# Same-engine ordering of the Vector engine's reused buffers in the FFN pipeline: the hidden chunk write `h_chunk` and its callers

A Trainium2 kernel in raw Bass, reviewed for correctness before it was run.

## The reference

~~~python
import numpy as np
import jax
import jax.numpy as jnp
def _softmax(x, axis=-1):
    return jax.nn.softmax(x, axis=axis)
def _gelu(x):
    return jax.nn.gelu(x, approximate=True)
def _silu(x):
    return jax.nn.silu(x)
def _sigmoid(x):
    return jax.nn.sigmoid(x)
def _layernorm(x, axis=-1, eps=1e-05):
    m = jnp.mean(x, axis=axis, keepdims=True)
    v = jnp.var(x, axis=axis, keepdims=True)
    return (x - m) / jnp.sqrt(v + eps)
def _scatter_add(tgt, idx, src, axis=0):
    return tgt.at[idx].add(src)
def _segment_sum(src, seg, n):
    return jax.ops.segment_sum(src, seg, n)
kernel_name = 'mk_decoder_preln_d1_seqx_r4_a886c4'
def setup_inputs(seed: int=0):
    np.random.seed(seed)
    _w = jnp.asarray
    def _rec_inputs():
        import jax
        import jax.numpy as jnp
        _rk = jax.random.key(seed)
        x = 7.22e-05 + 1 * jax.random.normal(jax.random.fold_in(_rk, 1), (4, 1024, 256), jnp.float32)
        _lenS = 1024 - jax.random.randint(jax.random.fold_in(_rk, 7), (4,), 0, max(1, 1024 // 4) + 1, jnp.int32)
        _lenS2 = 77 - jax.random.randint(jax.random.fold_in(_rk, 8), (4,), 0, max(1, 77 // 4) + 1, jnp.int32)
        _ctx_1024P = jax.random.normal(jax.random.fold_in(_rk, 11), (4, 16, 256), jnp.float32)
        _ctx_1024c = jax.random.dirichlet(jax.random.fold_in(_rk, 511), 0.3 * jnp.ones((16,), jnp.float32), (4, 77))
        _ctx_1024t = jnp.einsum('bsk,bkd->bsd', _ctx_1024c, _ctx_1024P)
        _ctx_1024t = _ctx_1024t * jax.lax.rsqrt(jnp.mean(jnp.square(_ctx_1024t)) + 1e-12) * 0.953939
        ctx_1024 = 0.00191187 + 0.999416 * (_ctx_1024t + 0.3 * jax.random.normal(jax.random.fold_in(_rk, 611), (4, 77, 256), jnp.float32))
        return (x, ctx_1024)
    x, ctx_1024 = _rec_inputs()
    def _L0_attn_setup():
        import jax, jax.numpy as jnp
        import numpy as np
        B, T, D, R = (4, 512, 256, 64)
        key = jax.random.key(seed)
        ks = jax.random.split(key, 13)
        x = jax.random.normal(ks[0], (B, T, D), jnp.float32)
        WQ = jax.random.normal(ks[1], (D, D), jnp.float32) * 0.02
        WK = jax.random.normal(ks[2], (D, D), jnp.float32) * 0.02
        WO = jax.random.normal(ks[3], (D, D), jnp.float32) * 0.02
        Winv = jnp.eye(D, dtype=jnp.float32) + 0.01 * jax.random.normal(ks[4], (D, D), jnp.float32)
        U_b = jax.random.normal(ks[5], (D, R), jnp.float32) * 0.02
        V_b = jax.random.normal(ks[6], (D, R), jnp.float32) * 0.02
        W_b = jax.random.normal(ks[7], (D, R), jnp.float32) * 0.02
        bias_b = jnp.zeros((D,), jnp.float32)
        U_t = jax.random.normal(ks[8], (D, R), jnp.float32) * 0.02
        V_t = jax.random.normal(ks[9], (D, R), jnp.float32) * 0.02
        W_t = jax.random.normal(ks[10], (D, R), jnp.float32) * 0.02
        X_t = jax.random.normal(ks[11], (D, R), jnp.float32) * 0.02
        bias_t = jnp.zeros((D,), jnp.float32)
        alpha_bi = jnp.float32(0.5)
        alpha_tri = jnp.float32(0.5)
        return {'x': x, 'WQ': WQ, 'WK': WK, 'WO': WO, 'Winv': Winv, 'U_b': U_b, 'V_b': V_b, 'W_b': W_b, 'bias_b': bias_b, 'U_t': U_t, 'V_t': V_t, 'W_t': W_t, 'X_t': X_t, 'bias_t': bias_t, 'alpha_bi': alpha_bi, 'alpha_tri': alpha_tri}
    _L0_attn_all = _L0_attn_setup()
    _L0_attn_in = {k: v for k, v in _L0_attn_all.items() if k in ('WQ', 'WK', 'WO', 'Winv', 'U_b', 'V_b', 'W_b', 'bias_b', 'U_t', 'V_t', 'W_t', 'X_t', 'bias_t', 'alpha_bi', 'alpha_tri')}
    del _L0_attn_all
    def _L0_xattn_setup():
        import jax, jax.numpy as jnp
        import numpy as np
        EPS = 1e-06
        def _rmsnorm(x, w, eps=EPS):
            x32 = x.astype(jnp.float32)
            var = jnp.mean(x32 * x32, axis=-1, keepdims=True)
            return (x32 * jax.lax.rsqrt(var + eps)).astype(x.dtype) * w
        key = jax.random.key(seed)
        ks = jax.random.split(key, 6)
        B, S, K, H = (4, 512, 64, 256)
        return {'hidden_states': jax.random.normal(ks[0], (B, S, H), jnp.float32), 'memory_state': jax.random.normal(ks[1], (B, K, H), jnp.float32), 'q_w': jax.random.normal(ks[2], (H, H), jnp.float32) * (1.0 / np.sqrt(H)), 'k_w': jax.random.normal(ks[3], (H, H), jnp.float32) * (1.0 / np.sqrt(H)), 'norm_w': jnp.ones((H,), jnp.float32), 'gate_w': jax.random.normal(ks[4], (H, H), jnp.float32) * 0.02, 'gate_b': jnp.zeros((H,), jnp.float32)}
    _L0_xattn_all = _L0_xattn_setup()
    _L0_xattn_in = {k: v for k, v in _L0_xattn_all.items() if k in ('q_w', 'k_w', 'norm_w', 'gate_w', 'gate_b')}
    del _L0_xattn_all
    def _L0_ffn_setup():
        import jax, jax.numpy as jnp
        import numpy as np
        BLOCK = 16
        _GRID = jnp.array([0.0, 0.5, 1.0, 1.5, 2.0, 3.0, 4.0, 6.0], dtype=jnp.float32)
        _MID = jnp.array([0.25, 0.75, 1.25, 1.75, 2.5, 3.5, 5.0], dtype=jnp.float32)
        def fp4_quant_dequant(x):
            shape = x.shape
            xb = x.reshape(shape[:-1] + (shape[-1] // BLOCK, BLOCK))
            scale = jnp.max(jnp.abs(xb), axis=-1, keepdims=True) / 6.0
            scale = jnp.maximum(scale, jnp.float32(1e-12))
            xn = xb / scale
            idx = jnp.searchsorted(_MID, jnp.abs(xn))
            q = _GRID[idx] * jnp.sign(xn) * scale
            return q.reshape(shape)
        def fp4_linear(x, w):
            xq = fp4_quant_dequant(x)
            wq = fp4_quant_dequant(w)
            return jnp.einsum('bsk,nk->bsn', xq, wq)
        key = jax.random.key(seed)
        k1, k2, k3, k4 = jax.random.split(key, 4)
        H, I = (256, 704)
        x = jax.random.normal(k1, (4, 1024, H), dtype=jnp.float32)
        w_gate = jax.random.normal(k2, (I, H), dtype=jnp.float32) * 0.02
        w_up = jax.random.normal(k3, (I, H), dtype=jnp.float32) * 0.02
        w_down = jax.random.normal(k4, (H, I), dtype=jnp.float32) * 0.02
        return {'x': x, 'w_gate': w_gate, 'w_up': w_up, 'w_down': w_down}
    _L0_ffn_all = _L0_ffn_setup()
    _L0_ffn_in = {k: v for k, v in _L0_ffn_all.items() if k in ('w_gate', 'w_up', 'w_down')}
    del _L0_ffn_all
    return {'x': x, 'ctx_1024': ctx_1024, 'L0_attn_WQ': _L0_attn_in['WQ'], 'L0_attn_WK': _L0_attn_in['WK'], 'L0_attn_WO': _L0_attn_in['WO'], 'L0_attn_Winv': _L0_attn_in['Winv'], 'L0_attn_U_b': _L0_attn_in['U_b'], 'L0_attn_V_b': _L0_attn_in['V_b'], 'L0_attn_W_b': _L0_attn_in['W_b'], 'L0_attn_bias_b': _L0_attn_in['bias_b'], 'L0_attn_U_t': _L0_attn_in['U_t'], 'L0_attn_V_t': _L0_attn_in['V_t'], 'L0_attn_W_t': _L0_attn_in['W_t'], 'L0_attn_X_t': _L0_attn_in['X_t'], 'L0_attn_bias_t': _L0_attn_in['bias_t'], 'L0_attn_alpha_bi': _L0_attn_in['alpha_bi'], 'L0_attn_alpha_tri': _L0_attn_in['alpha_tri'], 'L0_xattn_q_w': _L0_xattn_in['q_w'], 'L0_xattn_k_w': _L0_xattn_in['k_w'], 'L0_xattn_norm_w': _L0_xattn_in['norm_w'], 'L0_xattn_gate_w': _L0_xattn_in['gate_w'], 'L0_xattn_gate_b': _L0_xattn_in['gate_b'], 'L0_ffn_w_gate': _L0_ffn_in['w_gate'], 'L0_ffn_w_up': _L0_ffn_in['w_up'], 'L0_ffn_w_down': _L0_ffn_in['w_down']}
def reference(x, ctx_1024, L0_attn_WQ, L0_attn_WK, L0_attn_WO, L0_attn_Winv, L0_attn_U_b, L0_attn_V_b, L0_attn_W_b, L0_attn_bias_b, L0_attn_U_t, L0_attn_V_t, L0_attn_W_t, L0_attn_X_t, L0_attn_bias_t, L0_attn_alpha_bi, L0_attn_alpha_tri, L0_xattn_q_w, L0_xattn_k_w, L0_xattn_norm_w, L0_xattn_gate_w, L0_xattn_gate_b, L0_ffn_w_gate, L0_ffn_w_up, L0_ffn_w_down):
    import jax
    import jax.numpy as jnp
    def _L0_attn_ref(x, WQ, WK, WO, Winv, U_b, V_b, W_b, bias_b, U_t, V_t, W_t, X_t, bias_t, alpha_bi, alpha_tri):
        import jax, jax.numpy as jnp
        import numpy as np
        B, T, D, R = (4, 512, 256, 64)
        Tlen = x.shape[1]
        Q = x @ WQ.T
        K = x @ WK.T
        invQ = Q @ Winv.T
        invK = K @ Winv.T
        counts = jnp.arange(1, Tlen + 1, dtype=x.dtype)[None, :, None]
        z = jnp.cumsum(x, axis=1) / counts
        fwd_r = Q @ V_b * jnp.cumsum(K @ W_b, axis=1)
        inv_r = jnp.cumsum(invK @ V_b, axis=1) * (invQ @ W_b)
        tri_r = Q @ V_t * jnp.cumsum(K @ W_t, axis=1) * (z @ X_t)
        sum_fwd = fwd_r @ U_b.T + counts * bias_b
        sum_inv = inv_r @ U_b.T + counts * bias_b
        sum_tri = tri_r @ U_t.T + counts * bias_t
        out = (sum_fwd + alpha_bi * sum_inv + alpha_tri * sum_tri) / counts
        return out @ WO.T
    def _L0_xattn_ref(hidden_states, memory_state, q_w, k_w, norm_w, gate_w, gate_b):
        import jax, jax.numpy as jnp
        import numpy as np
        EPS = 1e-06
        def _rmsnorm(x, w, eps=EPS):
            x32 = x.astype(jnp.float32)
            var = jnp.mean(x32 * x32, axis=-1, keepdims=True)
            return (x32 * jax.lax.rsqrt(var + eps)).astype(x.dtype) * w
        B, S, H = hidden_states.shape
        K = memory_state.shape[1]
        scale = 1.0 / np.sqrt(H)
        normed = _rmsnorm(hidden_states, norm_w)
        v_pool = jnp.concatenate([normed, memory_state], axis=1)
        q = jnp.einsum('bsh,oh->bso', normed, q_w)
        k = jnp.einsum('bth,oh->bto', v_pool, k_w)
        logits = jnp.einsum('bsd,btd->bst', q, k) * scale
        local = jnp.tril(jnp.ones((S, S), bool))
        mask = jnp.concatenate([local, jnp.ones((S, K), bool)], axis=1)
        logits = jnp.where(mask[None], logits, -jnp.inf)
        attn = jax.nn.softmax(logits, axis=-1)
        h_tilde = jnp.einsum('bst,bth->bsh', attn, v_pool)
        alpha = jax.nn.sigmoid(jnp.einsum('bsh,oh->bso', hidden_states, gate_w) + gate_b)
        return (1.0 - alpha) * hidden_states + alpha * h_tilde
    def _L0_ffn_ref(x, w_gate, w_up, w_down):
        import jax, jax.numpy as jnp
        import numpy as np
        BLOCK = 16
        _GRID = jnp.array([0.0, 0.5, 1.0, 1.5, 2.0, 3.0, 4.0, 6.0], dtype=jnp.float32)
        _MID = jnp.array([0.25, 0.75, 1.25, 1.75, 2.5, 3.5, 5.0], dtype=jnp.float32)
        def fp4_quant_dequant(x):
            shape = x.shape
            xb = x.reshape(shape[:-1] + (shape[-1] // BLOCK, BLOCK))
            scale = jnp.max(jnp.abs(xb), axis=-1, keepdims=True) / 6.0
            scale = jnp.maximum(scale, jnp.float32(1e-12))
            xn = xb / scale
            idx = jnp.searchsorted(_MID, jnp.abs(xn))
            q = _GRID[idx] * jnp.sign(xn) * scale
            return q.reshape(shape)
        def fp4_linear(x, w):
            xq = fp4_quant_dequant(x)
            wq = fp4_quant_dequant(w)
            return jnp.einsum('bsk,nk->bsn', xq, wq)
        gate = fp4_linear(x, w_gate)
        y = fp4_linear(x, w_up)
        h = jax.nn.silu(gate) * y
        return fp4_linear(h, w_down)
    x = x + _L0_attn_ref(_layernorm(x, axis=-1), L0_attn_WQ, L0_attn_WK, L0_attn_WO, L0_attn_Winv, L0_attn_U_b, L0_attn_V_b, L0_attn_W_b, L0_attn_bias_b, L0_attn_U_t, L0_attn_V_t, L0_attn_W_t, L0_attn_X_t, L0_attn_bias_t, L0_attn_alpha_bi, L0_attn_alpha_tri)
    x = x + _L0_xattn_ref(_layernorm(x, axis=-1), ctx_1024, L0_xattn_q_w, L0_xattn_k_w, L0_xattn_norm_w, L0_xattn_gate_w, L0_xattn_gate_b)
    x = x + _L0_ffn_ref(_layernorm(x, axis=-1), L0_ffn_w_gate, L0_ffn_w_up, L0_ffn_w_down)
    return x
_drawn_inputs = setup_inputs
def setup_inputs(seed=0):
    import zlib
    import numpy as np
    out = dict(_drawn_inputs(seed))
    spreads = {'L0_attn_bias_b': (0.0, 0.8),
     'L0_attn_bias_t': (0.0, 2.0),
     'L0_xattn_norm_w': (1.0, 0.6),
     'L0_xattn_gate_b': (0.0, 2.0)}
    factors = {'L0_attn_WQ': 8.0,
     'L0_attn_WK': 8.0,
     'L0_attn_Winv': 8.0,
     'L0_attn_U_b': 8.0,
     'L0_attn_V_b': 8.0,
     'L0_attn_W_b': 8.0,
     'L0_attn_U_t': 24.212,
     'L0_attn_V_t': 28.387,
     'L0_attn_W_t': 24.876,
     'L0_attn_X_t': 24.214,
     'L0_ffn_w_gate': 12.703,
     'L0_ffn_w_up': 11.451,
     'L0_ffn_w_down': 11.289,
     'ctx_1024': 8.0,
     'L0_xattn_q_w': 8.0,
     'L0_xattn_k_w': 8.0,
     'L0_xattn_gate_w': 8.0}
    for name, (base, spread) in spreads.items():
        noise = np.random.default_rng([zlib.crc32(name.encode()), seed]).standard_normal(out[name].shape)
        drawn = base * np.exp(spread * noise) if base else spread * noise
        out[name] = jnp.asarray(drawn.astype(out[name].dtype))
    for name, factor in factors.items():
        out[name] = (out[name] * factor).astype(out[name].dtype)
    return out
~~~

## The kernel before

This version failed with a data race:

~~~text
RaceCondition: Single-core race (core 0)
WRITE(prob) without proper synchronization with prior op READ(prob) which is DVE instruction #788, but this WRITE is only synchronized with DVE instructions through #787.
Prior Instruction I-5221 : DVE TensorTensor wait:S[h_chain]>=3 out=[dt.float32@prob_set+1408:[[2304, 128], [1, 704]]] in=[dt.float32@prob_set+704:[[2304, 128], [1, 704]], dt.float32@hs_set+132:[[220, 128], [1, 44], [0, 16]]] op=AluOpType.mult  update:S[hy]++1
Current Instruction I-5223 : DVE TensorTensor wait:S[silu]>=3 out=[dt.float32@prob_set+704:[[2304, 128], [1, 352]]] in=[dt.float32@prob_set:[[2304, 128], [1, 352]], dt.float32@ps_set+1024:[[4096, 128], [1, 352]]] op=AluOpType.mult  update:S[hh]++1
~~~

Parts that the change does not touch are left out, as marked.

~~~python
from contextlib import ExitStack
import concourse.bass as bass
from concourse import mybir
F32 = mybir.dt.float32
F32R = mybir.dt.float32r
BF16 = mybir.dt.bfloat16
I32 = mybir.dt.int32
ALU = mybir.AluOpType
ACT = mybir.ActivationFunctionType
AX = mybir.AxisListType
P = 128
LN_EPS = 1e-5
RMS_EPS = 1e-6
QBLOCK = 16
FP4_TOP = 6.0
SCALE_FLOOR = 1e-12
TIE_DOWN = 1.0 + 2.0 ** -22
EXPONENT_BITS = 0x7F800000
ROUNDER = 1.5 * 2.0 ** 22
GRID_SLOPE = (0.17 * 2.0 ** 22) ** 0.5
GRID_FLOOR = 1.3 * 2.0 ** 22
MASKED = -1.0e30
START = 1
def decoder_layer(nc, x, ctx_in, WQ, WK, WO, Winv, U_b, V_b, W_b, bias_b, U_t, V_t, W_t, X_t, bias_t,
                  alpha_bi, alpha_tri, q_w, k_w, norm_w, gate_w, gate_b, w_gate, w_up, w_down, out):
    B, S, D = x.shape
    C = ctx_in.shape[1]
    R = U_b.shape[1]
    I = w_gate.shape[0]
    KD = D // P
    TPB = S // P
    NT = B * TPB
    HALF = TPB // 2
    HTOK = HALF * P
    KI = -(-I // P)
    ILAST = I - (KI - 1) * P
    CH = I // 2
    XB = D // QBLOCK
    HB = I // QBLOCK
    CTX0 = P - C
    PAD = C % 2
    OWN = PAD + C
    SCALE = float(D) ** -0.5
    assert D == 2 * P and HTOK == 512 and R == 64 and CH <= 512 and C <= P and CH % QBLOCK == 0
    chunks = [[list(range(c, min(c + 4, i + 2))) for c in range(0, i + 2, 4)] for i in range(TPB)]
    chunk0 = [sum(len(c) for c in chunks[:i]) for i in range(TPB + 1)]
    CPB = chunk0[TPB]
    NT_BANK = (0, 1, 6, 7)
    KEYS_BANK = (1, 6)
    GATES = [[0, 1], [2, 3], [], [], [4, 5], [], [6, 7], [], [], []]
    with ExitStack() as ctx:
        def sb(name, shape, dt=F32):
            return ctx.enter_context(nc.sbuf_tensor(name, shape, dt))
        def sem(name):
            return ctx.enter_context(nc.semaphore(name))
# ... lines 56 to 77 left out
        X = sb("X", [P, NT, D])
# ... lines 79 to 95 left out
        V = sb("V", [P, TPB, D])
# ... lines 97 to 113 left out
        RAW = 2 * KI * D + KD * I
        RPB = RAW // B
        RBLK = RPB // QBLOCK
# ... lines 117 to 119 left out
        wd_r = raw[:, 2 * KI * D:RAW].rearrange("p (a n) -> p a n", a=KD)
        assert RAW <= 9 * KD * D and RPB % QBLOCK == 0 and RAW % B == 0
        wm = sb("wm", [P, RPB])
        wsc = sb("wsc", [P, 4, RBLK])
# ... lines 124 to 162 left out
        ps = ctx.enter_context(nc.psum_tensor("ps", [P, 8, 512], F32))
# ... lines 164 to 244 left out
        s_h_chain = sem("h_chain")
        s_hy = sem("hy")
        s_hsq = sem("h_square")
        s_hmag = sem("h_magnitude")
# ... lines 249 to 262 left out
        def _(sp):
            def load(k, *pairs):
                for dst, src in pairs:
                    sp.dma_start(dst, src, allow_slow_non_contiguous=len(src.shape) == 2 and src.shape[1] <= KD).then_inc(w_in[k], 16)
            def load_x(b, halves=range(2)):
                for h in halves:
# ... lines 269 to 295 left out
        def _(pool):
# ... lines 297 to 318 left out
            def rstd_half(q, h):
                c = slice(h * HALF, (h + 1) * HALF)
                pool.wait_ge(s_mean_var1, q + 1)
                if not isinstance(q, int) or q >= 2:
                    pool.wait_ge(s_xn, q - 1)
                g.tensor_tensor(rstd1[:, c], mv[:, c, 1], powers[:, 0, 0:HALF], ALU.add).then_inc(s_var_eps1, 1)
# ... lines 325 to 367 left out
            def raw_part(b):
                part = raw[:, bass.ds(b * RPB, RPB)] if not isinstance(b, int) else raw[:, b * RPB:(b + 1) * RPB]
                return part, part.rearrange("p (b k) -> p b k", k=QBLOCK)
            def raw_scaled(b):
# ... lines 372 to 384 left out
            def rstd3_part(part):
# ... lines 386 to 389 left out
                g.tensor_tensor(rstd3[:, 0, c], rstd3[:, 0, c], powers[:, 2, c], ALU.pow).then_inc(s_rstd3, 1)
            def batch(b, more, ahead=False):
                base_half(b, 0)
                values_half(b, 1)
                base_half(b, 1)
                if not more:
                    rstd3_part(0)
                raw_scaled(b)
# ... lines 398 to 416 left out
            batch(B - 2, True)
            batch(B - 1, False)
            def round_x(m):
                pool.wait_ge(s_xmag, m + 1)
# ... lines 421 to 423 left out
                pool.wait_ge(s_x_rounded, m + 1)
                if not (isinstance(m, int) and m == 0):
                    pool.wait_ge(s_xq_turned, m)
                g.tensor_tensor(xq.rearrange("p (b k) -> p b k", k=QBLOCK), xy.rearrange("p (b k) -> p b k", k=QBLOCK),
                                xs[:, 1, :].unsqueeze(2).broadcast_to([P, XB, QBLOCK]), ALU.mult).then_inc(s_xq, 1)
            def round_h(n):
                pool.wait_ge(s_hmag, n + 1)
                if not (isinstance(n, int) and n == 0):
                    pool.wait_ge(s_hq, n)
                g.tensor_tensor(ht, hy, hm, ALU.add).then_inc(s_h_added, 1)
# ... lines 434 to 445 left out
        def _(act):
# ... lines 447 to 482 left out
            def norm2_half(b, h):
                q = b * 2 + h
                act.wait_ge(s_factors, q + 1)
                if not (isinstance(b, int) and b == 0):
                    act.wait_ge(s_nrm_turned, START + q * 2 - 2)
                    act.wait_ge(s_V, START + q - 1)
# ... lines 489 to 493 left out
            def hid_half(b, h):
                q = b * 2 + h
                act.wait_ge(s_factors, q + 1)
                if not (isinstance(b, int) and b == 0):
                    act.wait_ge(s_mix1, START + (b - 1) * TPB + (h + 1) * HALF)
                carry()
# ... lines 500 to 506 left out
            def exp_tile(b, i):
# ... lines 508 to 511 left out
                L = (i + 2) * P
# ... lines 513 to 540 left out
            def norm3(m, u):
                fixed = isinstance(m, int)
                act.wait_ge(s_shift3, 1 if fixed and m < NT - TPB else 2)
                if not (fixed and m < 2):
                    act.wait_ge(s_xy, m - 1)
                at = (lambda k: rstd3[:, k, m:m + 1]) if fixed else (lambda k: rstd3[:, k, bass.ds(m, 1)])
                a.activation(xh[u], X[:, m, :], ACT.Identity, bias=at(1), scale=at(0)).then_inc(s_xh, 1)
            def x_magnitude(m):
# ... lines 549 to 551 left out
                a.activation(xm, xsq, ACT.Identity, bias=mag_floor[:, 0:1]).then_inc(s_xmag, 1)
            def h_magnitude(n, first=False):
                act.wait_ge(s_hy, n + 1)
                if not first:
                    act.wait_ge(s_h_rounded, n)
                a.activation(hsq, hy, ACT.Square, scale=GRID_SLOPE).then_inc(s_hsq, 1)
                act.wait_ge(s_hsq, n + 1)
                a.activation(hm, hsq, ACT.Identity, bias=mag_floor[:, 0:1]).then_inc(s_hmag, 1)
            def batch(b, more, ahead=False):
                for i in range(TPB + 2):
                    if i < TPB:
                        exp_tile(b, i)
                    if 1 <= i <= TPB:
                        turn_tile(b, i - 1)
                    if more and i in (2, 5):
                        xnT_half(b * 2 + (2 + i // 5), i // 5)
                    if i == 0:
# ... lines 569 to 637 left out
            batch(B - 2, True)
            batch(B - 1, False)
            def x_high(m, u):
                act.wait_ge(s_xq_turned, m + 1)
                a.activation(xq_h[:, u, :, :], ps[:, 4, 0:KD * P].rearrange("p (k n) -> p k n", k=KD),
                             ACT.Copy).then_inc(s_xq_h, 1)
            def down_turn(n):
# ... lines 645 to 648 left out
                a.activation(hqT[0:ILAST, 5, :], ps[0:ILAST, 6, P:2 * P], ACT.Copy).then_inc(s_hqT, 1)
            def silu(n, c, first=False):
                act.wait_ge(s_gate_up, n * 2 + (c + 1))
                if not first:
                    act.wait_ge(s_hh, n * 2 - (1 - c))
                a.activation(sg[:, c * CH:(c + 1) * CH], ps[:, c, 0:CH], ACT.Silu).then_inc(s_silu, 1)
            def step(n, u, done=2, left=4):
                if left >= 1:
                    x_high(n + 1, 1 - u)
                silu(n, 1, first=(done == 0))
                if left >= 4:
                    norm3(n + 4, u)
                if done >= 2:
                    down_turn(n - 2)
                if left >= 3:
                    x_magnitude(n + 3)
                if left >= 1:
                    silu(n + 1, 0)
                h_magnitude(n, first=(done == 0))
            x_high(0, 0)
            x_magnitude(1)
            norm3(2, 0)
            norm3(3, 1)
            silu(0, 0, first=True)
            x_magnitude(2)
            for n in range(4):
                step(n, n % 2, done=n)
            with act.Fori(0, NT // 2 - 4) as pr:
                step(pr * 2 + 4, 0)
# ... lines 678 to 683 left out
        def _(pe):
            mm = nc.tensor.matmul
            turn = nc.tensor.transpose
            def mm_parts(o, weights, moving, start, stop, **kw):
                (wh, wl), (mh, ml) = weights, moving
                mm(o, wh, mh, start=start, stop=False, **kw)
                mm(o, wh, ml, start=False, stop=False, **kw)
                return mm(o, wl, mh, start=False, stop=stop, **kw)
            for s_ in (s_pv, s_nrm_turned, s_down):
                nc.tensor.sem_inc(s_, START)
# ... lines 694 to 744 left out
            def turn_xn(b, q, h):
                pe.wait_ge(s_xn, q + 1)
                if h:
                    pe.wait_ge(s_x1, b * TPB + HALF)
                elif not isinstance(q, int) or q:
                    pe.wait_ge(s_keys_l, q * 2)
                for j in range(2):
# ... lines 752 to 768 left out
            def y_half(b, h):
# ... lines 770 to 774 left out
                for i in range(h * HALF, (h + 1) * HALF):
                    c = slice(i * P, (i + 1) * P)
                    o = ps[:, 6 + i % HALF // 2, (i % 2) * D:(i % 2 + 1) * D]
                    mm(o, bi[:, c], out_w1[:], start=True, stop=False)
                    mm(o, tri[:, c], out_w2[:], start=False, stop=True).then_inc(s_y, 1)
            def turn_nrm(b, j):
                pe.wait_ge(s_nrm, b * 2 + (j // 2 + 1))
# ... lines 782 to 797 left out
            def gate_tile(b, i):
                if i >= 2 and i % 2 == 0:
                    pe.wait_ge(s_gz, b * TPB + i)
                c = slice(i * P, (i + 1) * P)
# ... lines 802 to 805 left out
            def logits_tile(b, i):
# ... lines 807 to 816 left out
                L = (i + 2) * P
                for lo in [v for v in (CTX0 - PAD, 512, 1024) if v < L]:
# ... lines 819 to 821 left out
                    for k in range(KD):
                        last = mm_parts(flat[:, lo:hi], (nT_h[:, k, q], nT_l[:, k, q]), (keys_h[:, k, t], keys_l[:, k, t]),
                                        start=(k == 0), stop=(k == KD - 1 and not diag), skip_group_check=diag)
                    if diag:
                        last = mm(flat[:, L - P:L], ident16[:], causal[:], start=False, stop=True,
                                  skip_group_check=True)
                last.then_inc(s_logits, 1)
# ... lines 829 to 840 left out
            def pv_tile(b, i):
# ... lines 842 to 846 left out
                crow = ctx_rows[:, b, :]
                mm(ps[:, 5, 0:D], probT[0:C, i % 2, 0, :], crow, start=True, stop=False)
                for m in range(1, i + 2):
                    last = mm(ps[:, 5, 0:D], probT[:, i % 2, m, :], V[:, m - 1, :], start=False, stop=(m == i + 1))
                last.then_inc(s_pv, 1)
            def turn_w(t):
# ... lines 853 to 870 left out
            def turn_wd(t):
# ... lines 872 to 881 left out
                last.then_inc(s_w_turned, 1)
            def x_turn(m, first=False):
                pe.wait_ge(s_xq, m + 1)
                if not first:
                    pe.wait_ge(s_xq_l, m)
                for k in range(KD):
                    last = turn(ps[:, 4, k * P:(k + 1) * P], xq[:, k * P:(k + 1) * P], ident[:])
                last.then_inc(s_xq_turned, 1)
            def batch(b, more, ahead=False):
                for i in range(TPB + 2):
                    if i < TPB:
                        logits_tile(b, i)
                    if more and i == 5:
                        y_half(b + 1, 0)
                    if 1 <= i <= TPB:
# ... lines 897 to 911 left out
                    if i == 1:
                        keys_products(b, 1)
                    if more and i == 6:
                        proj_tiles(b * 2 + 3, (0, 1))
                    if not more and i == TPB + 1:
                        pe.wait_ge(s_probT, START + B * CPB)
                        x_turn(0, first=True)
                    if i >= 2:
                        pv_tile(b, i - 2)
# ... lines 921 to 966 left out
            batch(B - 2, True)
            batch(B - 1, False)
            def gate_up(n, u, c, first=False):
                pe.wait_ge(s_xq_l, n + 1)
                if not first:
                    pe.wait_ge(s_hh, n * 2 - (1 - c))
                cols = slice(c * CH, (c + 1) * CH)
                for bank, wh, wl in ((c, wg_h, wg_l), (2 + c, wu_h, wu_l)):
                    for k in range(KD):
                        mm(ps[:, bank, 0:CH], xq_h[:, u, k, :], wh[:, k, cols], start=(k == 0), stop=False)
                        mm(ps[:, bank, 0:CH], xq_h[:, u, k, :], wl[:, k, cols], start=False, stop=False)
                        last = mm(ps[:, bank, 0:CH], xq_l[:, u, k, :], wh[:, k, cols], start=False,
                                  stop=(k == KD - 1))
                last.then_inc(s_gate_up, 1)
            def h_turn(n, first=False):
                pe.wait_ge(s_hq, n + 1)
                if not first:
                    pe.wait_ge(s_hqT, START + n)
                for k in range(KI):
# ... lines 986 to 988 left out
            def down(n):
# ... lines 990 to 994 left out
                last.then_inc(s_down, 1)
            def step(n, u, done=3, last=False):
                if not last:
                    x_turn(n + 1)
                gate_up(n, u, 1, first=(done == 0))
                if done >= 2:
                    h_turn(n - 2, first=(done == 2))
                if not last:
                    gate_up(n + 1, 1 - u, 0)
                if done >= 2:
                    down(n - 2)
            pe.wait_ge(s_w_h, 2 * KD)
            pe.wait_ge(s_w_l, 2 * KD)
            gate_up(0, 0, 0, first=True)
            for n in range(4):
                if n == 2:
                    pe.wait_ge(s_w_h, 2 * KD + 3)
                step(n, n % 2, done=n)
            with pe.Fori(0, NT // 2 - 4) as pr:
                step(pr * 2 + 4, 0)
# ... lines 1015 to 1021 left out
        def _(ve):
# ... lines 1023 to 1030 left out
            def norm1_half(b, q, h):
                wait_apart(x_in[h], b * 16 + 16)
                if not isinstance(b, int) or b:
                    wait_apart(s_rstd1, q - 1)
                c0 = h * HALF
# ... lines 1036 to 1103 left out
                if i >= 2:
                    ve.wait_ge(s_th, b * TPB + (i - 1))
                v.scalar_tensor_tensor(gz[:, i % 2, :], ps[:, 2, (i % 2) * D:(i % 2 + 1) * D], sm[:, 6, i:i + 1], gate_row[:],
                                       ALU.mult, ALU.add).then_inc(s_gz, 1)
            def max_tile(b, i):
                n = b * TPB + i
                ve.wait_ge(s_logits, n + 1)
                v.tensor_reduce(mx[:, i:i + 1], flat[:, CTX0:(i + 2) * P], AX.X, ALU.max).then_inc(s_max, 1)
                ve.wait_ge(s_max, n + 1)
                v.tensor_scalar(nbias[:, i:i + 1], mx[:, i:i + 1], -SCALE, None, ALU.mult).then_inc(s_neg_max, 1)
            def mix_tile(b, i):
                n = b * TPB + i
                ve.wait_ge(s_exp, START + n + 1)
                v.reciprocal(rinv[:, i:i + 1], rsum[:, i:i + 1]).then_inc(s_inv_sum, 1)
                ve.wait_ge(s_inv_sum, n + 1)
                ve.wait_ge(s_pv, START + n + 1)
                v.scalar_tensor_tensor(dmix[:, 0, :], ps[:, 5, 0:D], rinv[:, i:i + 1], hid[:, i, :], ALU.mult,
                                       ALU.subtract).then_inc(s_mix1, 1)
                ve.wait_ge(s_mix1, START + n + 1)
                ve.wait_ge(s_th, n + 1)
                v.scalar_tensor_tensor(dmix[:, 1, :], th[:, i % HALF, :], 1.0, dmix[:, 0, :], ALU.add,
                                       ALU.mult).then_inc(s_mix2, 1)
                ve.wait_ge(s_mix2, n + 1)
                ve.wait_ge(s_base, b * 2 + (i // HALF + 1))
                v.scalar_tensor_tensor(X[:, n, :], dmix[:, 1, :], 0.5, X[:, n, :], ALU.mult, ALU.add).then_inc(s_x2, 1)
                wait_apart(s_x2, n + 1)
                v.bn_stats(st3[:], X[:, n, :]).then_inc(s_stats3, 1)
                wait_apart(s_stats3, n + 1)
                v.bn_aggr(mv3_tile[:], st3[:]).then_inc(s_aggr3, 1)
                ve.wait_ge(s_aggr3, n + 1)
                v.tensor_copy(mv3[:, n, :], mv3_tile[:]).then_inc(s_mean_var3, 1)
            def raw_scales(b):
                part = raw[:, bass.ds(b * RPB, RPB)] if not isinstance(b, int) else raw[:, b * RPB:(b + 1) * RPB]
                ve.wait_ge(w_in[5], 16 * 5)
                v.tensor_reduce(wsc[:, 0, :], part.rearrange("p (b k) -> p b k", k=QBLOCK), AX.X, ALU.max,
                                apply_absolute_value=True).then_inc(s_raw_chain, 1)
                ve.wait_ge(s_raw_chain, b * 3 + 1)
                v.tensor_scalar(wsc[:, 1, :], wsc[:, 0, :], 1.0 / FP4_TOP, SCALE_FLOOR, ALU.mult, ALU.max)
                v.tensor_scalar(wsc[:, 2, :], wsc[:, 0, :], TIE_DOWN / FP4_TOP, SCALE_FLOOR, ALU.mult,
                                ALU.max).then_inc(s_raw_chain, 1)
                ve.wait_ge(s_raw_chain, b * 3 + 2)
                v.reciprocal(wsc[:, 3, :], wsc[:, 2, :]).then_inc(s_raw_scales, 1)
            def raw_rounder(b):
                part = raw[:, bass.ds(b * RPB, RPB)] if not isinstance(b, int) else raw[:, b * RPB:(b + 1) * RPB]
                ve.wait_ge(s_raw_scaled, b + 1)
                v.tensor_scalar(wm[:].bitcast(I32), part.bitcast(I32), EXPONENT_BITS, None,
                                ALU.bitwise_and).then_inc(s_raw_chain, 1)
                ve.wait_ge(s_raw_chain, b * 3 + 3)
                v.tensor_scalar(wm[:], wm[:], 1.0, ROUNDER, ALU.max, ALU.mult).then_inc(s_raw_rounder, 1)
            def w_low(t):
                hi, lo = ((wg_h, wg_l), (wu_h, wu_l))[t // KD]
                ve.wait_ge(s_w_h, t + 1)
                two = lambda w: w[:, t % KD, :].rearrange("p (c n) -> p c n", c=2)
                v.tensor_tensor(two(lo), ps[:, 6:8, 0:CH], two(hi).bitcast(F32), ALU.subtract).then_inc(s_w_l, 1)
            def shift3(part):
                c = slice(0, NT - TPB) if part == 0 else slice(NT - TPB, NT)
                ve.wait_ge(s_rstd3, 2 * part + 2)
                v.scalar_tensor_tensor(rstd3[:, 1, c], mv3[:, c, 0], -1.0, rstd3[:, 0, c], ALU.mult,
                                       ALU.mult).then_inc(s_shift3, 1)
            blk = lambda t: t.rearrange("p (b k) -> p b k", k=QBLOCK)
            wide = lambda s_, nb: s_.unsqueeze(2).broadcast_to([P, nb, QBLOCK])
            XSTEPS, HSTEPS = 3, 3
            def x_max(m, u):
                ve.wait_ge(s_xh, m + 1)
                v.tensor_reduce(xs[:, 0, :], blk(xh[u]), AX.X, ALU.max, apply_absolute_value=True).then_inc(s_x_chain, 1)
            def x_scales(m):
                ve.wait_ge(s_x_chain, m * XSTEPS + 1)
                if not (isinstance(m, int) and m == 0):
                    ve.wait_ge(s_xq, m)
                v.tensor_scalar(xs[:, 1, :], xs[:, 0, :], 1.0 / FP4_TOP, SCALE_FLOOR, ALU.mult, ALU.max)
                v.tensor_scalar(xs[:, 2, :], xs[:, 0, :], TIE_DOWN / FP4_TOP, SCALE_FLOOR, ALU.mult, ALU.max).then_inc(s_x_chain, 1)
            def x_inverse(m):
                ve.wait_ge(s_x_chain, m * XSTEPS + 2)
                v.reciprocal(xs[:, 3, :], xs[:, 2, :]).then_inc(s_x_chain, 1)
            def x_scaled(m, u):
                ve.wait_ge(s_x_chain, m * XSTEPS + 3)
                v.tensor_tensor(blk(xy), blk(xh[u]), wide(xs[:, 3, :], XB), ALU.mult).then_inc(s_xy, 1)
            def x_low(m, u):
                ve.wait_ge(s_xq_h, m + 1)
                v.tensor_tensor(xq_l[:, u, :, :], ps[:, 4, 0:KD * P].rearrange("p (k n) -> p k n", k=KD),
                                xq_h[:, u, :, :].bitcast(F32), ALU.subtract).then_inc(s_xq_l, 1)
            def x_chain(m):
                x_max(m, m % 2)
                x_scales(m)
                x_inverse(m)
                x_scaled(m, m % 2)
            def batch(b, more, ahead=False):
                for i in range(TPB + 2):
                    if 1 <= i < TPB:
                        max_tile(b, i)
                    if more:
                        if i == 4:
                            tri_half(b * 2 + 2, 0)
                        if i == 5:
                            x1_half(b + 1, 0)
                        if i == 7:
                            tri_half(b * 2 + 3, 1)
                        if i == TPB:
                            x1_half(b + 1, 1)
                            nT_low(b + 1, (0, 1))
                            ctx_keys_low(b + 1)
                        if i == TPB + 1:
                            max_tile(b + 1, 0)
                    for t in GATES[i]:
                        gate_tile(b, t)
                    if i == 0:
                        nT_low(b, (2, 3))
                    if i == 1:
                        keys_low(b, 1)
                    if more:
                        if i == 6:
                            bi_half(b + 1, b * 2 + 3, 1)
                    if i == 4:
                        raw_scales(b)
                    if not more and i == TPB + 1:
                        x_low(0, 0)
                        x_chain(2)
                        x_low(1, 1)
                    if i >= 2:
                        mix_tile(b, i - 2)
                    if i == 5:
                        raw_rounder(b)
                    if more:
                        if i == 2:
                            xnT_low(b * 2 + 2)
                        if i == 3:
                            bi_half(b + 1, b * 2 + 2, 0)
                        if i == 5:
                            xnT_low(b * 2 + 3)
                        if i in (5, 7) and ahead:
                            norm1_half(b + 2, b * 2 + (4 + i // 7), i // 7)
                        if i == TPB:
                            keys_low(b + 1, 0)
                    else:
                        if 3 <= i < 3 + 2 * KD:
                            w_low(i - 3)
                        if i == 6:
                            shift3(0)
                        if i in (7, 8):
                            x_chain(i - 7)
            norm1_half(0, 0, 0)
            ve.wait_ge(prep_mm, 1)
            v.tensor_copy(inner[:], ps[:, 0, 0:2 * P].rearrange("p (j n) -> p j n", j=KD)).then_inc(prep_v, 1)
            norm1_half(0, 1, 1)
            ve.wait_ge(s_const, 1)
            v.reciprocal(inv_count[:], tok[:])
            xnT_low(0)
            ve.wait_ge(prep_ev, 1)
            for m in range(KD):
                low(proj_l[:, m, 0:5 * R], ps[:, m, 0:5 * R], proj_h[:, m, 0:5 * R])
                low(proj_l[:, m, 6 * R:7 * R], ps[:, m, 5 * R:6 * R], proj_h[:, m, 6 * R:7 * R])
            low(proj_l[:, :, 5 * R:6 * R], xt[:], proj_h[:, :, 5 * R:6 * R]).then_inc(prep_v, 1)
            ve.wait_ge(w_in[2], 16 * 7)
            v.tensor_scalar(ub2[:, :, R:2 * R], ub2[:, :, 0:R], alphas[:, 0:1], None, ALU.mult)
            v.tensor_scalar(ut2[:, :, 0:R], ut[:], alphas[:, 1:2], None, ALU.mult)
            v.scalar_tensor_tensor(bb[:], bb[:], alphas[:, 0:1], bb[:], ALU.mult, ALU.add).then_inc(s_prep_chain, 1)
            ve.wait_ge(s_prep_chain, 1)
            v.scalar_tensor_tensor(ut2[:, :, R], bt[:], alphas[:, 1:2], bb[:], ALU.mult, ALU.add).then_inc(prep_v, 1)
            v.reciprocal(inv_row[R:2 * R, 0:HTOK], pos[R:2 * R, 0:HTOK])
            v.tensor_copy(tri[R:R + 1, :], pos[R:R + 1, :]).then_inc(prep_v, 1)
            ve.wait_ge(prep_v, 4)
            bi_half(0, 0, 0)
            tri_half(0, 0)
            ve.wait_ge(prep_mm, 6)
            ve.wait_ge(w_in[3], 16 * 6)
            for m in range(KD):
                last = v.tensor_tensor(att_wT[:, m, :], ps[:, 5, m * D:(m + 1) * D], norm_row[:], ALU.mult)
            last.then_inc(prep_v, 1)
            ve.wait_ge(prep_v, 5)
            for m in range(KD):
                last = v.tensor_scalar(att_w[:, m, :], att_wT[:, m, :], norm_col[:, m:m + 1], None, ALU.mult)
            last.then_inc(s_prep_chain, 1)
            ve.wait_ge(s_prep_chain, 2)
            v.tensor_copy(att_h, att_w).then_inc(s_prep_chain, 1)
            ve.wait_ge(s_prep_chain, 3)
            low(att_l, att_w, att_h).then_inc(prep_v, 1)
            x1_half(0, 0)
            xnT_low(1)
            v.reciprocal(inv_row[R:2 * R, HTOK:S], pos[R:2 * R, HTOK:S]).then_inc(prep_v, 1)
            ve.wait_ge(prep_v, 7)
            bi_half(0, 1, 1)
            tri_half(1, 1)
            nT_low(0, (0, 1))
            x1_half(0, 1)
            ve.wait_ge(prep_ev, 3)
            low(gwT_l, ps[:, 3, :].rearrange("p (j n) -> p j n", j=KD), gwT_h).then_inc(prep_v, 1)
            ctx_keys_low(0)
            if PAD:
                low(keys_l[:, :, 0:PAD], ctx_keys[:, :, 0:PAD], keys_h[:, :, 0:PAD])
            keys_low(0, 0)
            norm1_half(1, 2, 0)
            norm1_half(1, 3, 1)
            ve.wait_ge(prep_mm, 8)
            v.memset(wg_r[:, KI - 1, :], 0.0)
            v.memset(wu_r[:, KI - 1, :], 0.0).then_inc(s_pad_cleared, 1)
            max_tile(0, 0)
            with ve.Fori(0, B - 2) as b:
                batch(b, True, ahead=True)
            batch(B - 2, True)
            batch(B - 1, False)
            def h_chunk(n, c):
                ve.wait_ge(s_silu, n * 2 + (c + 1))
                v.tensor_tensor(hh[:, c * CH:(c + 1) * CH], sg[:, c * CH:(c + 1) * CH], ps[:, 2 + c, 0:CH],
                                ALU.mult).then_inc(s_hh, 1)
            def h_max(n):
                ve.wait_ge(s_hh, n * 2 + 2)
                v.tensor_reduce(hs[:, 0, :], blk(hh), AX.X, ALU.max, apply_absolute_value=True).then_inc(s_h_chain, 1)
            def h_scales(n, row):
                ve.wait_ge(s_h_chain, n * HSTEPS + 1)
                v.tensor_scalar(hs[:, row, :], hs[:, 0, :], 1.0 / FP4_TOP, SCALE_FLOOR, ALU.mult, ALU.max)
                v.tensor_scalar(hs[:, 2, :], hs[:, 0, :], TIE_DOWN / FP4_TOP, SCALE_FLOOR, ALU.mult, ALU.max).then_inc(s_h_chain, 1)
            def h_inverse(n):
                ve.wait_ge(s_h_chain, n * HSTEPS + 2)
                v.reciprocal(hs[:, 3, :], hs[:, 2, :]).then_inc(s_h_chain, 1)
            def h_scaled(n, first):
                ve.wait_ge(s_h_chain, n * HSTEPS + 3)
                if not first:
                    ve.wait_ge(s_h_added, n)
                v.tensor_tensor(blk(hy), blk(hh), wide(hs[:, 3, :], HB), ALU.mult).then_inc(s_hy, 1)
            def h_rescaled(n, row, first=False):
                ve.wait_ge(s_h_rounded, n + 1)
                if not first:
                    ve.wait_ge(s_hq_turned, n)
                v.tensor_tensor(blk(hq), blk(ht), wide(hs[:, row, :], HB), ALU.mult).then_inc(s_hq, 1)
            def last_sum(n):
                ve.wait_ge(s_down, START + n + 1)
                v.tensor_tensor(X[:, n, :], ps[:, 7, 0:D], X[:, n, :], ALU.add).then_inc(s_out_ready, 1)
            def step(n, u, done=3, left=3):
                row, row_before = (1, 4) if u == 0 else (4, 1)
                ahead = left >= 3
                h_chunk(n, 0)
                if ahead:
                    x_max(n + 3, 1 - u)
                if done >= 3:
                    last_sum(n - 3)
                if ahead:
                    x_scales(n + 3)
                if left >= 1 and done:
                    x_low(n + 1, 1 - u)
                h_chunk(n, 1)
                if ahead:
                    x_inverse(n + 3)
                h_max(n)
                if ahead:
                    x_scaled(n + 3, 1 - u)
                h_scales(n, row)
                h_inverse(n)
                h_scaled(n, first=(done == 0))
                if done >= 1:
                    h_rescaled(n - 1, row_before, first=(done == 1))
            for n in range(4):
                step(n, n % 2, done=n)
                if n == 2:
                    shift3(1)
            with ve.Fori(0, NT // 2 - 4) as pr:
                step(pr * 2 + 4, 0)
                step(pr * 2 + 5, 1)
            for n in range(NT - 4, NT):
                step(n, n % 2, left=NT - 1 - n)
            ve.wait_ge(s_hmag, NT)
            v.tensor_tensor(ht, hy, hm, ALU.add).then_inc(s_h_added, 1)
            ve.wait_ge(s_h_added, NT)
            v.tensor_tensor(ht, ht, hm, ALU.subtract).then_inc(s_h_rounded, 1)
            h_rescaled(NT - 1, 4)
            for n in range(NT - 3, NT):
                last_sum(n)
_INS = ['x', 'ctx_1024', 'L0_attn_WQ', 'L0_attn_WK', 'L0_attn_WO', 'L0_attn_Winv', 'L0_attn_U_b', 'L0_attn_V_b',
        'L0_attn_W_b', 'L0_attn_bias_b', 'L0_attn_U_t', 'L0_attn_V_t', 'L0_attn_W_t', 'L0_attn_X_t',
        'L0_attn_bias_t', 'L0_attn_alpha_bi', 'L0_attn_alpha_tri', 'L0_xattn_q_w', 'L0_xattn_k_w',
        'L0_xattn_norm_w', 'L0_xattn_gate_w', 'L0_xattn_gate_b', 'L0_ffn_w_gate', 'L0_ffn_w_up', 'L0_ffn_w_down']
def kernel(**inputs):
    import numpy as _np
    import concourse.bacc as _bacc
    from concourse import mybir as _mybir
    from concourse.bass_utils import run_bass_kernel_spmd as _run
    nc = _bacc.Bacc("TRN2", target_bir_lowering=False, num_devices=1)
    arrays, args = {}, []
    for name in _INS:
        a = _np.ascontiguousarray(inputs[name])
        if a.ndim < 1 or a.size == 1:
            a = a.reshape(1, 1)
        arrays[f"in_{name}_dram"] = a
        args.append(nc.dram_tensor(f"in_{name}_dram", a.shape, _mybir.dt.from_np(a.dtype), kind="ExternalInput").ap())
    shape = tuple(inputs["x"].shape)
    args.append(nc.dram_tensor("out_0_dram", shape, _mybir.dt.float32, kind="ExternalOutput").ap())
    decoder_layer(nc, *args)
    r = _run(nc, [arrays], core_ids=[0])
    return r.results[0]["out_0_dram"]
~~~

## The change

The FFN phase runs one 128-token tile per step on the Vector engine: it forms `hh` from SiLU and the up projection, finds block scales, and writes the scaled copy `hy` for FP4 rounding. `hh` has a single buffer, so the next tile's first chunk must not overwrite it while `h_scaled` of the previous tile still reads it. The change makes `h_chunk(n, 0)` wait until `s_hy` has reached n, the count posted by `h_scaled(n - 1)`. Tile 0 has no predecessor and skips the wait through `first`.

~~~diff
--- before.py
+++ after.py
@@ -1300,9 +1300,11 @@
             with ve.Fori(0, B - 2) as b:
                 batch(b, True, ahead=True)
             batch(B - 2, True)
             batch(B - 1, False)
-            def h_chunk(n, c):
+            def h_chunk(n, c, first=False):
+                if c == 0 and not first:
+                    ve.wait_ge(s_hy, n)
                 ve.wait_ge(s_silu, n * 2 + (c + 1))
                 v.tensor_tensor(hh[:, c * CH:(c + 1) * CH], sg[:, c * CH:(c + 1) * CH], ps[:, 2 + c, 0:CH],
                                 ALU.mult).then_inc(s_hh, 1)
             def h_max(n):
@@ -1330,9 +1332,9 @@
                 v.tensor_tensor(X[:, n, :], ps[:, 7, 0:D], X[:, n, :], ALU.add).then_inc(s_out_ready, 1)
             def step(n, u, done=3, left=3):
                 row, row_before = (1, 4) if u == 0 else (4, 1)
                 ahead = left >= 3
-                h_chunk(n, 0)
+                h_chunk(n, 0, first=(done == 0))
                 if ahead:
                     x_max(n + 3, 1 - u)
                 if done >= 3:
                     last_sum(n - 3)
~~~

## The check

The check is the build for the chip, then a run in the instruction-level simulator with its race detector on. The run must end, and the outputs must be finite and agree with the reference within bounds. The ways it can end:

A. it passes
B. a data race: two accesses to the same memory (SBUF, PSUM or DRAM) that nothing orders, a PSUM bank conflict among them
C. a semaphore race: a wait that different increments can meet, or an increment or clear that is not ordered with a wait and can change what the wait sees
D. deadlock or hang: instructions wait on each other for ever, whether the build finds the cycle, the simulator stops, or the run times out
E. NaN or inf turns up in an output or on the way
F. wrong values: finite, but they differ from the reference by more than the check allows
G. a read of memory that was never written or still holds another tile's data, or an access out of bounds
H. the build refuses the kernel: no space, an operand or instruction that the hardware rules do not allow, or a check of the builder such as low-precision accumulation
I. the chip stops the program with an error

## The review, before the run

**The reported race.** `h_scaled(n-1)` reads all of `hh` and posts `s_hy`, one increment per tile. `h_chunk(n, 0)` now runs `ve.wait_ge(s_hy, n)`, which is exactly the count after `h_scaled(n-1)`. Chunk 1 has no wait of its own, but it follows on the same engine after chunk 0 has waited. The tool message counts synchronisation "through #787", so a wait covers every earlier Vector instruction too. This race is closed for n = 1 to 31, including the `Fori` trips (n = 4 to 27), where `done=3` keeps the wait.

**Deadlock.** The awaited `h_scaled(n-1)` is earlier in the same Vector stream and does not depend on tile n's first chunk. No cycle is added.

**Checked and found ordered:**
- `sg`: `silu(n, c)` waits `s_hh >= 2n-(1-c)`, which is `h_chunk(n-1, c)`. PE's `gate_up` uses the same count for its banks.
- `hs` row 0, row 2 and row 3: rewrites follow waits on `s_hh`, `s_h_chain` or the new `s_hy`.
- `hs` rows 1 and 4: `h_scales(n, row)` overwrites what `h_rescaled(n-2)` read. `h_max(n)` has by then waited `s_hh >= 2n+2`, past that read.
- `hy`: `h_scaled(n)` waits `s_h_added >= n`. Pool's add for tile n-1 itself waits for ACT's magnitude.
- `hsq`, `hm`: ACT waits `s_h_rounded >= n`, behind Pool's last use.
- `hq`: `h_rescaled(n)` waits `s_hq_turned >= n`.
- `xs`, `xy`: `x_scales` waits `s_x_chain >= 3m+1` and `s_xq >= m`. `x_inverse` and `x_scaled` wait steps 2 and 3.
- `xq_l`: `x_low` waits `s_xq_h`, behind an `x_turn` that PE issues after the old slot's last `gate_up`.
- `X`: `last_sum` covers tiles 0 to 28 inside the steps and 29 to 31 at the tail.

**The doubtful place: `ht` at the tail.** For tiles 0 to 30 Pool writes `ht`, and `round_h(n)` waits `s_hq >= n`, so `h_rescaled(n-1)` has finished reading it. For tile 31 the Vector engine does this work itself:

`ve.wait_ge(s_hmag, NT)`
`v.tensor_tensor(ht, hy, hm, ALU.add)`

The instruction just before is `h_rescaled(30, 1)`, the end of `step(31)`. It reads `blk(ht)` and posts `s_hq` to 31. Nothing on the Vector engine waits for that count.

An indirect path through `s_hmag = 32` would have to exist:
- ACT's `h_magnitude(31)` waits `s_hy >= 32`, posted by `h_scaled(31)`, which is issued before `h_rescaled(30)`.
- It also waits `s_h_rounded >= 31`. Pool's `round_h(30)` behind that waits only `s_hq >= 30`, which is `h_rescaled(29)`.
- In the same ACT step `down_turn(29)` precedes it. The matching `h_turn(29)` needs `s_hq >= 30`, again `h_rescaled(29)`.

The best reach is therefore `h_scaled(31)`, one instruction short of the `ht` reader. This has the same shape as the reported fault: a Vector write over what the immediately preceding Vector instruction reads, with a wait on an ACT semaphore that does not cover it. The detector did not accept program order there. Queue order and transitivity do not help here either. The old run stopped at tile 1, so this tail was never tested.

The following subtract waits `s_h_added >= NT`, and `h_rescaled(31)` waits `s_h_rounded >= 32`; both are ordered. The missing term is a wait such as `s_hq >= NT - 1` before the add.

**Numerics and shapes.** Untouched by the change; the tail arithmetic matches Pool's. Left-out lines could hide aliasing of `ht` or a different ACT tail, but no wait in the visible `step` puts `h_magnitude(31)` behind `h_rescaled(30)`.

**Least trust:** the Vector write to `ht` after the last `step`.

Chances: A 0.14, B 0.78, C 0.01, D 0.02, E 0.01, F 0.02, G 0.01, H 0.01, I 0.00.

Forecast: B

## The result

The version failed with a data race.

~~~text
RaceCondition: Single-core race (core 0)
WRITE(probT) without proper synchronization with prior op READ(probT) which is DVE instruction #1236, but this WRITE is only synchronized with DVE instructions through #1235.
Prior Instruction I-5557 : DVE TensorTensor wait:S[hq_turned]>=30 out=[dt.float32@probT_set+1408:[[2304, 128], [1, 704]]] in=[dt.float32@probT_set+704:[[2304, 128], [1, 704]], dt.float32@hs_set+44:[[220, 128], [1, 44], [0, 16]]] op=AluOpType.mult  update:S[hq]++1
Current Instruction I-5559 : DVE TensorTensor wait:S[h_magnitude]>=32 out=[dt.float32@probT_set+704:[[2304, 128], [1, 704]]] in=[dt.float32@prob_set+1408:[[2304, 128], [1, 704]], dt.bfloat16@probT_set+704:[[4608, 128], [1, 704]]] op=AluOpType.add  update:S[h_added]++1
~~~

## The repair

A later version passed the same check. Against the failing version:

~~~diff
--- before.py
+++ after.py
@@ -1357,18 +1357,19 @@
                 step(n, n % 2, done=n)
                 if n == 2:
                     shift3(1)
             with ve.Fori(0, NT // 2 - 4) as pr:
                 step(pr * 2 + 4, 0)
                 step(pr * 2 + 5, 1)
             for n in range(NT - 4, NT):
                 step(n, n % 2, left=NT - 1 - n)
             ve.wait_ge(s_hmag, NT)
+            ve.wait_ge(s_hq, NT - 1)
             v.tensor_tensor(ht, hy, hm, ALU.add).then_inc(s_h_added, 1)
             ve.wait_ge(s_h_added, NT)
             v.tensor_tensor(ht, ht, hm, ALU.subtract).then_inc(s_h_rounded, 1)
             h_rescaled(NT - 1, 4)
             for n in range(NT - 3, NT):
                 last_sum(n)
 _INS = ['x', 'ctx_1024', 'L0_attn_WQ', 'L0_attn_WK', 'L0_attn_WO', 'L0_attn_Winv', 'L0_attn_U_b', 'L0_attn_V_b',
         'L0_attn_W_b', 'L0_attn_bias_b', 'L0_attn_U_t', 'L0_attn_V_t', 'L0_attn_W_t', 'L0_attn_X_t',
         'L0_attn_bias_t', 'L0_attn_alpha_bi', 'L0_attn_alpha_tri', 'L0_xattn_q_w', 'L0_xattn_k_w',
~~~

## Why

**The fault.** The change closed the race it was written for and left a second one of the same kind, which the earlier run never reached. For the last tile the Vector engine does the rounding that Pool does for the tiles before it:

`ve.wait_ge(s_hmag, NT)`
`v.tensor_tensor(ht, hy, hm, ALU.add).then_inc(s_h_added, 1)`

The Vector instruction just before this add is `h_rescaled(30, 1)`, which ends `step(31)`. It reads `blk(ht)` and posts `s_hq` to 31. Nothing on the Vector engine waits for that count before `ht` is written again.

**Matching the message.** I-5557 waits `S[hq_turned]>=30`, which is `ve.wait_ge(s_hq_turned, n)` with n = 30. It reads `probT_set+704` and updates `S[hq]`. Its scale operand is at `hs_set+44`, and 44 elements is one row of `hs`, so this is row 1, the `row_before` of an odd step. I-5559 waits `S[h_magnitude]>=32` and writes `probT_set+704`. So `ht` is the memory that the tool calls `probT`.

**Counting the instruction numbers.** In the first run `h_scaled(0)` was DVE #788, since its wait `h_chain>=3` is n = 0. From there to the end of `step(31)` the code issues these Vector instructions:
- steps 1 and 2: 14 each, plus one for `shift3(1)`
- step 3: 15
- steps 4 to 27, the 12 loop trips: 24 × 15 = 360
- steps 28 to 31: 15, 10, 10 and 9

The sum is 448, and 788 + 448 = 1236. So #1236 is `h_rescaled(30, 1)` and #1235 is `h_scaled(31)`.

**Why coverage ends at #1235.** `h_scaled(31)` raises `s_hy` to 32. ACT's `h_magnitude(31)` waits for that and raises `s_hmag` to 32, which the add awaits. The other wait there, `s_h_rounded >= 31`, leads through Pool's `round_h(30)`, which waits `s_hq >= 30`. That is `h_rescaled(29)`. No chain reaches `s_hq = 31`.

**Why earlier tiles are clean.** Pool's `round_h(n)` carries `pool.wait_ge(s_hq, n)` before its own add into `ht`. The Vector copy of that code kept the wait on `s_hmag` and lacks the wait on `s_hq`.

**The repair.** The one added line is `ve.wait_ge(s_hq, NT - 1)`, and it is the whole diff. It waits for 31, the increment that `h_rescaled(30, 1)` attaches to itself, so the read has completed before the write starts. This is a real ordering and not a way round the check; it is the term that `round_h(31)` would have had on Pool. It cannot deadlock, because the holder `h_rescaled(30, 1)` stands earlier in the same stream and does not depend on the add.

The later version passed with only this line added, so the `h_chunk` wait was sufficient for its own race and the check found no further fault behind this one. What the runs do not show is whether the unordered write ever changed a value.

## On a chip

Harm on a chip is not shown. The Trainium skill's VectorE page reports stale data between consecutive Vector instructions without a semaphore, but for a read after a write, and this is a write after a read. If the add did overtake the reader, elements of `hq` of tile 30 would be built from tile 31's sums and come out wrong.

## The review in hindsight

The review was right in letter and place. The deciding step was to leave the changed lines once they checked out and to ask the same question of the other reused buffers up to the end of the stream: "The instruction just before is `h_rescaled(30, 1)`". It then looked for an indirect order through `s_hmag = 32` and found "The best reach is therefore `h_scaled(31)`, one instruction short of the `ht` reader." The message says exactly that with #1235 and #1236.

It also named the missing term, `s_hq >= NT - 1`, which is the repair line. It observed that the first run had stopped at tile 1, so the tail had never been tested. No real flaw in the argument shows.

## What to carry to other kernels

When a race on one reused buffer is repaired, check every other buffer of the pipeline for the same shape, up to the last instruction of the stream, because the detector stops at its first finding. Where a tail does by hand on one engine what a loop did on another, compare the two wait by wait: a guard against overwriting is easily lost when reader and writer come to sit on the same engine. A wait on another engine's semaphore by itself covers the waiting engine's own earlier instructions only as far as the waits behind that increment reach, so follow the chain back and see at which instruction number it ends.
